# A change to a kernel

A Trainium2 kernel in raw Bass. Each change is traced through the code before it is run; then its result is given, and at the end why.

## The inputs

From the reference program:

~~~python
kernel_name = 'mk_gnn_resnorm_d4_gnn_r32_5a0b48'
~~~

The reference program's inputs, by name, type and shape:

~~~text
x: float32 [3125, 64]
src: int32 [53125]
dst: int32 [53125]
edge_attr_64: float32 [53125, 64]
edge_weight: float32 [53125]
edge_weight_n2: float32 [53125]
L0_gnn_W1: float32 [64, 256]
L0_gnn_a1_src: float32 [8, 32]
L0_gnn_a1_dst: float32 [8, 32]
L0_gnn_b1: float32 [256]
L0_gnn_W2: float32 [256, 64]
L0_gnn_a2_src: float32 [1, 64]
L0_gnn_a2_dst: float32 [1, 64]
L0_gnn_b2: float32 [64]
L1_gnn_Wn: float32 [64, 64]
L1_gnn_bn: float32 [64]
L1_gnn_We1: float32 [64, 64]
L1_gnn_be1: float32 [64]
L1_gnn_We2: float32 [64, 64]
L1_gnn_be2: float32 [64]
L1_gnn_Wc: float32 [64, 64]
L1_gnn_bc: float32 [64]
L1_gnn_Wp: float32 [64, 64]
L1_gnn_bp: float32 [64]
L2_gnn_l1_wq: float32 [64, 128]
L2_gnn_l1_bq: float32 [128]
L2_gnn_l1_wk: float32 [64, 128]
L2_gnn_l1_bk: float32 [128]
L2_gnn_l1_wv: float32 [64, 128]
L2_gnn_l1_bv: float32 [128]
L2_gnn_l1_ws: float32 [64, 64]
L2_gnn_l1_bs: float32 [64]
L2_gnn_l2_wq: float32 [64, 128]
L2_gnn_l2_bq: float32 [128]
L2_gnn_l2_wk: float32 [64, 128]
L2_gnn_l2_bk: float32 [128]
L2_gnn_l2_wv: float32 [64, 128]
L2_gnn_l2_bv: float32 [128]
L2_gnn_l2_ws: float32 [64, 64]
L2_gnn_l2_bs: float32 [64]
L3_gnn_W_low: float32 [64, 64]
L3_gnn_W_high: float32 [64, 64]
L3_gnn_W_mlp: float32 [64, 64]
L3_gnn_av_low: float32 [64, 1]
L3_gnn_av_high: float32 [64, 1]
L3_gnn_av_mlp: float32 [64, 1]
L3_gnn_att_vec: float32 [3, 3]
~~~

## The kernel

This version passes the check below. Parts that the changes do not touch are left out, as marked.

~~~python
from contextlib import ExitStack
import concourse.bass as bass
from concourse import mybir
P = 128
N, D, E = 3125, 64, 53125
KN = -(-N // P)
NPAD = KN * P
T = -(-E // P)
T += -T % 8
EPAD = T * P
G = 8
RING = 4
STEPS = T + KN - 1
S = STEPS + -STEPS % (G * RING)
NG = S // G
REAL = -(-STEPS // G)
HEAD_CHUNKS = [(lo, min(lo + 4, REAL)) for lo in range(0, REAL, 4)]
CHUNKS = [(0, 15), (15, 29), (29, 40), (40, 47), (47, 52), (52, REAL)]
C = 4
TP, SP = T // C, S // C
X1 = D + 1
U = X1 + 1
PER_BANK = 512 // U
HEADS, HID = 8, 32
BIG = 1e30
LOG2 = 0.6931471805599453
EPS = 1e-5
# ... lines 28 to 33 left out
AX = mybir.AxisListType.X
class Signal:
    def __init__(self, handle):
        self.sem, self.base = handle, 0
def build(nc, a, out):
    with ExitStack() as ctx:
        def sb(name, shape, dt=F32):
            return ctx.enter_context(nc.sbuf_tensor(name, shape, dt))
        def sem(name):
            return ctx.enter_context(nc.semaphore(name))
        ps = ctx.enter_context(nc.psum_tensor("ps", [P, 8, 512], F32))
        xs = sb("xs", [P, KN, X1])
        x_all = sb("x_all", [P, S * X1])
        arena = sb("arena", [P, 12800])
        score = sb("score", [P, S * HEADS])
        dsel = sb("dsel", [P, S])
        src_i = sb("src_i", [P, S], I32)
        step_i = sb("step_i", [2, S], I32)[0:1, :]
# ... lines 52 to 57 stand in the diff
        work = sb("work", [P, 6 * 512])
        oh_s, msg = work[:, 0:2 * 512], work[:, 2 * 512:6 * 512]
        wbuf = sb("wbuf", [P, 456])
        small = sb("small", [P, 6 * KN])
        def view(t, at, *shape):
            n = 1
            for k in shape:
                n *= k
            v = t[:, at:at + n]
            if len(shape) == 2:
                v = v.rearrange("p (a b) -> p a b", b=shape[1])
            if len(shape) == 3:
                v = v.rearrange("p (a b c) -> p a b c", b=shape[1], c=shape[2])
            return v
        xa = view(x_all, 0, S, X1)
        loaded = Signal(sem("loaded"))
        stored = Signal(sem("stored"))
        chain = Signal(sem("vector_chain"))
        to_act = Signal(sem("vector_for_scalar"))
        from_act = Signal(sem("scalar_for_vector"))
        to_pe = Signal(sem("vector_for_tensor"))
        from_pe = Signal(sem("tensor_for_vector"))
        pool_done = Signal(sem("pool_done"))
        turned = Signal(sem("turned"))
# ... lines 82 to 87 stand in the diff
            def __getitem__(self, ins):
                chain.base += 1
                ins.then_inc(chain.sem, 1)
                self.eng.wait_ge(chain.sem, chain.base)
        def hand(eng, signal):
            signal.base += 1
            eng.nop().then_inc(signal.sem, 1)
        def load(pairs):
            with nc.Block() as block:
                @block.sync
                def _(sp):
                    for dst, src in pairs:
                        sp.dma_start(dst, src).then_inc(loaded.sem, 16)
                        loaded.base += 16
                    sp.wait_ge(loaded.sem, loaded.base)
        def store(pairs):
            with nc.Block() as block:
                @block.sync
                def _(sp):
                    for dst, src in pairs:
                        sp.dma_start(dst, src).then_inc(stored.sem, 16)
                        stored.base += 16
                    sp.wait_ge(stored.sem, stored.base)
        def dense(sources, weights, dest):
            tensor, scalar, vector = dense_programs(sources, weights, dest)
            with nc.Block() as block:
                @block.tensor
                def _(pe):
                    tensor(pe)
                @block.scalar
                def _(act):
                    scalar(act)
# ... lines 120 to 129 stand in the diff
            def tensor(pe):
                def turn(n):
                    i, nj = blocks[n]
                    if n >= 2:
                        pe.wait_ge(turned_sb.sem, s0 + n - 1)
                    for m in range(M):
                        for j in range(nj):
                            last = nc.tensor.transpose(ps[0:K[m], 3 * (n % 2) + m, j * P:(j + 1) * P],
                                                       sources[m][:, i + j, :], ident[:, :])
                    last.then_inc(turned.sem, 1)
                def multiply(n):
                    i, nj = blocks[n]
                    pe.wait_ge(turned_sb.sem, s0 + n + 1)
                    if n >= 1:
                        pe.wait_ge(taken.sem, k0 + n)
# ... lines 145 to 150 left out
                    last.then_inc(product.sem, 1)
# ... lines 152 to 156 left out
            def scalar(act):
                for n, (i, nj) in enumerate(blocks):
                    act.wait_ge(turned.sem, t0 + n + 1)
                    if n >= 2:
                        act.wait_ge(product.sem, p0 + n - 1)
                    for m in range(M):
                        last = nc.scalar.copy(xT[0:K[m], n % 2, m, 0:nj * P],
                                              ps[0:K[m], 3 * (n % 2) + m, 0:nj * P])
                    last.then_inc(turned_sb.sem, 1)
            def vector(dve):
                for n, (i, nj) in enumerate(blocks):
                    dve.wait_ge(product.sem, p0 + n + 1)
# ... lines 169 to 175 stand in the diff
            product.base += len(blocks)
            taken.base += len(blocks)
            return tensor, scalar, vector
        def on_vector(steps, scalar=()):
            with nc.Block() as block:
                count = [0, 0]
                a0, r0 = to_act.base, from_act.base
                @block.vector
                def _(dve):
                    v = Vector(dve)
                    def ask():
                        count[0] += 1
                        dve.nop().then_inc(to_act.sem, 1)
                        dve.wait_ge(from_act.sem, r0 + count[0])
                    steps(v, ask)
                if scalar:
                    @block.scalar
                    def _(act):
                        for n, run in enumerate(scalar):
                            act.wait_ge(to_act.sem, a0 + n + 1)
                            run().then_inc(from_act.sem, 1)
                to_act.base += len(scalar)
                from_act.base += len(scalar)
        V = nc.vector
        def split(v, x, parts, by_column=False):
            width = x.shape[2]
# ... lines 202 to 206 left out
        def bc(ap, *shape):
            return ap.to_broadcast([ap.shape[0], *shape])
        def layernorm(y, scratch, dest):
            mean, var = small[:, 0:KN], small[:, KN:2 * KN]
            std, inv = small[:, 2 * KN:3 * KN], small[:, 3 * KN:4 * KN]
            def steps(v, ask):
# ... lines 213 to 263 left out
        def take_sums(dest, narrow=False):
# ... lines 265 to 273 left out
        def aggregate(weight, table):
            W = 2 * D
            acc = view(arena, 3584, KN, W)
            at = 3584 + KN * W
            oh, messages = view(arena, at, 2 * G, P), view(arena, at + 2 * G * P, 2 * G, W)
            ready, done = sem_take("messages_ready"), sem_take("batch_multiplied")
            onehot_ready = sem_take("onehots_ready")
            gathered = [sem_take("gathered") for _ in range(RING)]
            with nc.Block() as block:
                pool_gathers(block, table, gathered)
                @block.tensor
                def _(pe):
                    frame_sums(True)
                    for g in range(REAL):
                        blocks = load_steps(step_i, mybir.EngineType.PE, g * G, G)
                        pe.wait_ge(onehot_ready, g + 1)
                        pe.wait_ge(ready, g + 1)
# ... lines 291 to 295 left out
                def _(act):
                    for g in range(REAL):
# ... lines 298 to 300 left out
                        for j in range(G):
                            for h in range(2):
                                last = nc.scalar.activation(messages[:, g % 2 * G + j, h * D:(h + 1) * D], xa[:, g * G + j, 0:D], ACT.Copy,
                                                            scale=weight[:, g * G + j, h:h + 1])
                        last.then_inc(ready, 1)
                @block.vector
                def _(dve):
                    for g in range(REAL):
                        half = slice(g % 2 * G, (g % 2 + 1) * G)
                        if g >= 2:
                            dve.wait_ge(done, g - 1)
                        compare_steps(oh[:, half, :], g * G).then_inc(onehot_ready, 1)
# ... lines 313 to 320 stand in the diff
            RW = X1 if dot else W
            two = H < 8
            Q = 1 if two else 4
            HS = H // Q
            held = 40 if dot else REAL if two else 12
            xr = view(x_all, 0, held * G, RW)
# ... lines 327 to 331 left out
            sum_of = [halves[:, k % (2 if two else 1), :].rearrange("p (k w) -> p k w", w=W) for k in range(2)]
# ... lines 333 to 342 left out
            if dot:
                messages, prod = view(work, 0, 2, G, W), view(x_all, sums_at + 2 * KN * W, G, W)
# ... lines 345 to 348 left out
            rows = view(score, at, 3, S)[0:HS]
# ... lines 350 to 382 left out
            messages_ready, done, summed = sem_take("messages_ready"), sem_take("step_multiplied"), sem_take("step_summed")
            weights_in = sem_take("weights_taken")
# ... lines 385 to 390 left out
            def order():
# ... lines 392 to 422 left out
                    if g + 1 in ends:
                        yield "bend", ends.index(g + 1)
                        parts += [(ends.index(g + 1), k) for k in range(4)]
# ... lines 426 to 431 stand in the diff
                    for g in range(REAL):
                        if g >= 8:
                            pool.wait_ge(gathered[g % 8], 16 * G * (g // 8))
                        if g >= held:
                            pool.wait_ge(done, G * (g - held + 1))
# ... lines 437 to 443 left out
                def _(sp):
                    def load_T(g):
                        what = onehotT_dram[g] if dot else dst_dram[g * G:(g + 1) * G, :].rearrange("s e -> (s e)").partition_broadcast(P)
                        sp.dma_start(ohT[:, g % SLOTS, :], what).then_inc(ohT_in[g % SLOTS], 16)
                    def load_one(g):
                        sp.dma_start(oh[:, g % 2, :], onehot_dram[g]).then_inc(oh_in[g % 2], 16)
                    def load_flags(c):
                        lo, n = chunks[c][0] * G, (chunks[c][1] - chunks[c][0]) * G
                        for q in range(Q):
                            here = slice(q * n, (q + 1) * n)
                            for k, at in enumerate((flag_f, flag_b)):
                                sp.dma_start(at[here], flags_dram[k, lo:lo + n, :].unsqueeze(1).to_broadcast([n, HS, P])).then_inc(flags_in, 16)
                            for k, at in enumerate((in_first, in_last)):
                                sp.dma_start(at[here], flags_dram[k + 2, lo:lo + n, :]).then_inc(flags_in, 16)
                    for g in range(SLOTS):
                        load_T(g)
                    sp.dma_start(rows.rearrange("p n s -> p (n s)"), rows_dram[0:HS, :]).then_inc(rows_in, 16)
# ... lines 461 to 465 left out
                    for what, n in order():
# ... lines 467 to 480 left out
                        if what == "sums" and dot and n[0] + 2 < REAL:
                            sp.wait_ge(done, (n[0] + 1) * G)
                            load_one(n[0] + 2)
                        if what == "softmax" and n[1] == 3 and n[0] + 1 < len(chunks):
                            sp.wait_ge(flags_used, n[0] + 1)
# ... lines 486 to 491 stand in the diff
                        for k in range(2):
                            sp.wait_ge(oh_kept[k], 16 * len(range(k, REAL, 2)))
                @block.tensor
                def _(pe):
# ... lines 496 to 515 left out
                    def softmax(c, k):
                        lo, hi = chunks[c][0] * G, chunks[c][1] * G
# ... lines 518 to 553 left out
                    def sums(s):
# ... lines 555 to 558 left out
                        if s in starts and s:
                            pe.wait_ge(weights_in, starts.index(s) + 1)
# ... lines 561 to 563 left out
                        if two:
                            pe.wait_ge(messages_ready, s + 1)
                        for j in range(G):
                            n = s * G + j
                            if not two:
                                pe.wait_ge(messages_ready, n + 1)
                            if n >= BANKS:
                                pe.wait_ge(summed, n + 2 - BANKS)
                            row = messages[:, s % 2, j, :] if dot else xr[:, n % (held * G), :]
# ... lines 573 to 577 left out
                    if first is not None:
                        first[0](pe)
                        pe.wait_ge(parted, 1)
                    for what, n in order():
                        if what == "scores":
                            scores(n)
                        if what == "softmax":
# ... lines 585 to 590 stand in the diff
                        act.wait_ge(ohT_in[g % SLOTS], 16 * (g // SLOTS + 1))
                        nc.scalar.activation(ohT[:, g % SLOTS, :], ohT[:, g % SLOTS, :], ACT.Abs, bias=minus_lane[:, :]).then_inc(measured, 1)
                        act.wait_ge(measured, count_measured())
                        nc.scalar.activation(ohT[:, g % SLOTS, :], ohT[:, g % SLOTS, :], ACT.Relu, bias=1.0, scale=-1.0).then_inc(ohT_made, 1)
# ... lines 595 to 598 left out
                    def onehots(s):
                        if s >= 2:
                            act.wait_ge(done, (s - 1) * G)
                        for j in range(G):
                            last = nc.scalar.activation(oh[:, s % 2, j * P:(j + 1) * P], lane[:, :], ACT.Abs,
                                                        bias=dsel[:, s * G + j:s * G + j + 1], scale=-1.0)
                        last.then_inc(measured, 1)
                        act.wait_ge(measured, count_measured())
                        nc.scalar.activation(oh[:, s % 2, :], oh[:, s % 2, :], ACT.Relu, bias=1.0, scale=-1.0).then_inc(oh_made, 1)
                    def both_heads(s):
                        c = [k for k, (lo, hi) in enumerate(chunks) if lo <= s < hi][0]
                        act.wait_ge(weights_in, c + 1)
                        if s >= 2:
                            act.wait_ge(done, (s - 1) * G)
                        for j in range(G):
                            n = s * G + j
                            for h in range(2):
# ... lines 616 to 621 stand in the diff
                            act.wait_ge(scores_out, c + 1)
                            nc.scalar.copy(scT[0:m].rearrange("p h e -> p (h e)"), ps[0:m, SOFT, 0:HS * P]).then_inc(scores_in, 1)
                        if k == 3:
# ... lines 625 to 629 left out
                    if first is not None:
                        first[1](act)
                    for what, n in order():
                        if what == "scores" and not dot:
# ... lines 634 to 647 stand in the diff
                    def here(g):
                        return xr[:, g % held * G:(g % held + 1) * G, :]
                    def scores(g):
                        dve.wait_ge(given, g + 1)
                        dve.wait_ge(gathered[g % 8], 16 * G * (g // 8 + 1))
                        if not dot:
                            at = here(g)[:, :, F:F + H]
# ... lines 655 to 668 left out
                    def reduce(g):
                        dve.wait_ge(multiplied, g + 1)
                        V.tensor_reduce(sc[:, g * G:(g + 1) * G, :].rearrange("p g h -> p (g h)"),
                                        prod.rearrange("p g (h x) -> p (g h) x", h=H), AX, ALU.add).then_inc(scored, 1)
                    def softmax(c, k):
                        lo, hi = chunks[c][0] * G, chunks[c][1] * G
# ... lines 675 to 721 left out
                        if k == 3:
# ... lines 723 to 735 left out
                            V.tensor_tensor(scT[0:m], scT[0:m], bwd[0:m], ALU.subtract).then_inc(centred, 1)
                            if not dot:
                                V.tensor_tensor(fwd[0:m], bwd[0:m], is_last[0:m].unsqueeze(1).to_broadcast([m, HS, P]), ALU.mult).then_inc(top_ready, 1)
                            dve.nop().then_inc(flags_used, 1)
                        if k == 4:
# ... lines 741 to 751 left out
                            dve.nop().then_inc(weights_in, 1)
                    def onehots(s):
                        if s >= 2:
                            dve.wait_ge(done, (s - 1) * G)
                            if keep:
                                dve.wait_ge(oh_kept[s % 2], 16 * (s // 2))
                        compare_steps(oh[:, s % 2, :].rearrange("p (j e) -> p j e", j=G), s * G).then_inc(oh_made, 1)
# ... lines 759 to 769 stand in the diff
                        V.tensor_tensor(at, at, row[:, F:F + H].unsqueeze(2).to_broadcast([P, H, hid]), ALU.mult).then_inc(messages_ready, 1)
                    scaled = [0]
                    def scale_up_to(n, last):
                        while not two and scaled[0] <= min(n, last):
                            scale_step(scaled[0])
                            scaled[0] += 1
                    def sums(s, ahead, blocks):
# ... lines 777 to 793 left out
                        for j in range(G):
# ... lines 795 to 798 left out
                            at = sum_of[n % 2][:, bass.ds(blocks[j], 1), :].rearrange("p a w -> p (a w)")
                            V.tensor_tensor(at, at, ps[:, STEP_BANK + n % BANKS, 0:W], ALU.add).then_inc(summed, 1)
                            if j == 3 and ahead is not None:
# ... lines 802 to 808 stand in the diff
                        beside.vector(dve)
                    V.memset(factors, 1.0)
                    V.memset(halves, 0.0).then_inc(summed, 1)
                    if dot:
                        v[V.memset(xr[:, :, D:X1], 1.0)]
                    blocks = load_steps(step_i, mybir.EngineType.DVE, 0, G)
                    for what, n in order():
# ... lines 816 to 821 left out
                        if what == "softmax":
                            softmax(n[0], n[1] + 1)
                        if what == "messages":
                            messages_of(n)
                        if what == "sums":
                            sums(*n, blocks)
                            if n[0] + 1 < REAL:
# ... lines 829 to 834 stand in the diff
            F = row.shape[2]
            none, tot = view(work_at, 0, KN, H), view(work_at, KN * H, KN, H)
            pair = view(work_at, 2 * KN * H, 2, KN, H)
            sums, den, top = acc[:, :, 0:F], acc[:, :, F:F + H], acc[:, :, F + H:F + 2 * H]
# ... lines 839 to 844 stand in the diff
                v[V.tensor_tensor(tot, top, own, ALU.max)]
                v[V.tensor_tensor(pair[:, 0], top, tot, ALU.subtract)]
                v[V.tensor_tensor(pair[:, 1], own, tot, ALU.subtract)]
                ask()
# ... lines 849 to 858 left out
        def order_edges(raw_i, next_i, raw_f, rows, ea_sorted, raw_sorted):
            NB = -(-NPAD // 512)
# ... lines 861 to 865 left out
            idx_i, spare, none, spare_2 = (view(x_all, at + 3 + n, 1).bitcast(I32) for n in range(4))
            places = view(x_all, at + 4 * P + 2 * T, 4 * T).bitcast(I32)
            spare_f = view(x_all, at + 8, 1)
            row, features = view(x_all, at + P, D + 4), view(x_all, at + 2 * P, P)[0:D]
# ... lines 870 to 874 left out
                def _(pool):
                    pool.iota(node_no, [[1, NPAD]], base=0, channel_multiplier=0, allow_small_or_imprecise_dtypes=True)
                    pool.iota(before, [[-1, P]], base=0, channel_multiplier=1, allow_small_or_imprecise_dtypes=True)
                @block.tensor
                def _(pe):
                    pe.wait_ge(flagged, 1)
                    nc.tensor.matmul(ps[:, 0, 0:1], ones, base, start=True, stop=True).then_inc(count_in, 1)
# ... lines 882 to 901 left out
                def _(sp):
                    with if_unsorted(sp):
                        sp.dma_start(ew_in, a["ew"]).then_inc(ea_in, 16)
                        with sp.Fori(0, T) as t:
                            sp.wait_ge(tile_done, t + 1)
                            sp.dma_start(features, a["ea"][bass.ds(t, 1), :, :].rearrange("a d e -> (a d) e")).then_inc(ea_in, 16)
# ... lines 908 to 1012 left out
                def _(pe):
                    with if_unsorted(pe):
                        with pe.Fori(0, T) as t:
                            pe.wait_ge(row_in, t * 16 + 16)
                            nc.tensor.matmul(ps[:, 1, 0:P], ident[:, :], ident[:, :], start=True, stop=True)
                            nc.tensor.transpose(ps[0:D, 0, 0:P], row[:, 0:D], ident[:, :]).then_inc(turned_out, 1)
                @block.vector
                def _(dve):
                    with if_unsorted(dve):
                        with dve.Fori(0, T) as t:
                            dve.wait_ge(turned_out, t + 1)
                            V.tensor_copy(features, ps[0:D, 0, 0:P]).then_inc(features_ready, 1)
                        dve.wait_ge(row_in, 16 * T + 16)
                        V.tensor_copy(raw_f.rearrange("p b t -> p t b"), raw_sorted[:, :, 0:2])
# ... lines 1027 to 1032 left out
        F = HEADS * HID
# ... lines 1034 to 1037 left out
        fill_ready, weights_in = sem_take("fill_ready"), sem_take("first_weights_in")
# ... lines 1039 to 1065 left out
            def _(dve):
                v = Vector(dve)
                V.memset(next_i, NPAD).then_inc(fill_ready, 1)
                V.memset(zeros, 0.0)
                V.memset(xs[:, :, D:X1], 1.0)
                dve.wait_ge(weights_in, 48)
                v[V.tensor_tensor(t1, att1, W1[:, 0:F].unsqueeze(1).to_broadcast([D, 2, F]), ALU.mult)]
                V.tensor_reduce(W1[:, F:F + 2 * HEADS], t1.rearrange("p a (h c) -> p (a h) c", c=HID), AX, ALU.add)
        pool_done.base += 1
        flags_dram = nc.dram_tensor("flags", (4, S, P), F32).ap()
        dst_dram = nc.dram_tensor("dst_in_block", (S, P), BF16).ap()
        rows_dram = nc.dram_tensor("rows", (HEADS, 3 * S), F32).ap()
        tiles_dram = nc.dram_tensor("tiles", (1, S), I32).ap()
        ew_dram = nc.dram_tensor("ew_by_step", (P, S, 2), F32).ap()
        table0 = nc.dram_tensor("table0", (NPAD, HEADS * HID + HEADS), F32).ap()
# ... lines 1081 to 1097 left out
        rows = view(x_all, 9700, 3, S)[0:HEADS]
# ... lines 1099 to 1107 left out
        batches = [(i, min(4, KN - i)) for i in range(0, KN, 4)]
# ... lines 1109 to 1212 left out
                def turn(n):
                    i, nj = batches[n]
                    if n >= 2:
                        pe.wait_ge(nodes_in, n - 1)
                    for j in range(nj):
                        last = nc.tensor.transpose(ps[0:D, 4 + n % 2, j * P:(j + 1) * P], xs[:, i + j, 0:D], ident[:, :])
                    last.then_inc(nodes_turned, 1)
# ... lines 1220 to 1282 left out
            def vector(dve):
                dve.wait_ge(ew_turned, 1)
                V.tensor_copy(ewT.rearrange("p (b c) e -> p b (c e)", b=2), ps[0:TP, 0:2, :]).then_inc(ewT_in, 1)
                dve.wait_ge(ew_out, 1)
                V.tensor_copy(ew_step.rearrange("p s h -> p h s"), ps[:, 2:4, 0:S]).then_inc(ew_taken, 1)
            @staticmethod
            def sync(sp):
                sp.wait_ge(ew_taken, 1)
                sp.dma_start(ew_dram, ew_step).then_inc(stored.sem, 16)
                stored.base += 16
                sp.wait_ge(stored.sem, stored.base)
        def table(name, width):
            return nc.dram_tensor(name, (NPAD, width), F32).ap()
        def rows_of(t):
            return t.rearrange("(k p) d -> p k d", p=P)
        xw = xs[:, :, 0:D]
        node = [view(x_all, n * KN * D, KN, D) for n in range(8)]
        wide_x = view(x_all, 8 * KN * D, KN, 4 * D)
        onehot_dram = nc.dram_tensor("onehots", (REAL, P, G * P), F32).ap()
        onehotT_dram = nc.dram_tensor("onehots_turned", (REAL, P, G * P), BF16).ap()
        acc = attend(table0, HEADS, tab0, HID, HEAD_CHUNKS, beside=EdgeWeights)
# ... lines 1304 to 1316 left out
        def steps(v, ask):
            for n in range(2):
                v[V.tensor_tensor(t2[:, n, :].rearrange("p (m c) -> p m c", m=2), W2a[:, :, 0:D],
                                  att2[:, n:n + 1, :].to_broadcast([P, 2, D]), ALU.mult)]
                v[V.tensor_reduce(W2a[:, :, D + n], t2[:, n, :].rearrange("p (m c) -> p m c", m=2), AX, ALU.add)]
        on_vector(steps)
        neg = view(x_all, 0, KN, 256)
        def steps(v, ask):
            v[V.tensor_tensor(h1, h1, b1.unsqueeze(1).to_broadcast([P, KN, 256]), ALU.add)]
            v[V.tensor_scalar(neg, h1, 0.0, None, ALU.min)]
            ask()
            v[V.tensor_scalar(h1, h1, 0.0, -1.0, ALU.max, ALU.add)]
            v[V.tensor_tensor(h1, h1, neg, ALU.add)]
# ... lines 1330 to 1335 left out
        def steps(v, ask):
            v[V.tensor_copy(row1, h2[:, :, 0:X1])]
            v[V.tensor_copy(b2_keep, b2)]
            v[V.tensor_tensor(own1, h2[:, :, D:X1], h2[:, :, X1:X1 + 1], ALU.add)]
            v[V.scalar_tensor_tensor(out=own1, in0=own1, scalar=0.2, in1=own1, op0=ALU.mult, op1=ALU.max)]
            split(v, h2[:, :, X1:X1 + 1], tab1, by_column=True)
# ... lines 1342 to 1344 left out
        acc = attend(table1, 1, tab1, D, CHUNKS, keep=True)
# ... lines 1346 to 1350 left out
        def steps(v, ask):
            v[V.tensor_tensor(y, y, b2_keep.unsqueeze(1).to_broadcast([P, KN, D]), ALU.add)]
            v[V.tensor_tensor(y, y, xw, ALU.add)]
# ... lines 1354 to 1360 left out
        def steps(v, ask):
            v[V.memset(We1, 0.0)]
            v[V.memset(wbuf[:, 7 * D + 1:7 * D + 2], 0.5)]
# ... lines 1364 to 1374 left out
        acc = view(arena, 0, KN, X1)
# ... lines 1376 to 1381 left out
        ea_in, hid = [sem_take("edge_features") for _ in range(2)], sem_take("hidden_product")
# ... lines 1383 to 1388 left out
        with nc.Block() as block:
# ... lines 1390 to 1470 left out
            def _(dve):
# ... lines 1472 to 1480 left out
                def body(g, r, slot):
# ... lines 1482 to 1493 left out
                    if inside(g):
                        dve.wait_ge(filt, g + 1)
                        V.tensor_tensor(z2.rearrange("p (b g d) -> p b g d", b=2, d=D),
                                        ps[:, 6:8, 0:4 * D].rearrange("p b (g d) -> p b g d", d=D),
                                        be2.unsqueeze(1).unsqueeze(1).to_broadcast([P, 2, G // 2, D]), ALU.add).then_inc(z_ready, 1)
# ... lines 1499 to 1509 left out
        def steps(v, ask):
            v[V.memset(acc[:, :, D:X1], 1.0)]
# ... lines 1512 to 1517 left out
        def steps(v, ask):
            ask()
            ask()
            ask()
            ask()
            v[V.memset(u[:, :, D:X1], 1.0)]
            v[V.scalar_tensor_tensor(out=uu, in0=w, scalar=-LOG2, in1=zz, op0=ALU.add, op1=ALU.add)]
        on_vector(steps, [lambda: nc.scalar.activation(w, zz, ACT.Relu), lambda: nc.scalar.activation(zz, zz, ACT.Abs),
                          lambda: nc.scalar.activation(zz, zz, ACT.Exp, scale=-1.0),
# ... lines 1527 to 1595 stand in the diff
        dense([acc, xw], [Wlh, Wm], h_all)
        feats = small[:, 0:3 * KN].rearrange("p (n k) -> p n k", n=3)
        logits = small[:, 3 * KN:6 * KN].rearrange("p (n k) -> p n k", n=3)
        extra = view(msg, 0, 2, KN)
        y = node[3]
        def steps(v, ask):
# ... lines 1602 to 1645 left out
    arrays["ew"] = np.ascontiguousarray(np.stack([tiles(i["edge_weight"]), tiles(i["edge_weight_n2"])], 1))
# ... lines 1647 to 1674 left out
~~~

## The check

Each version is built for the chip and then run in the instruction-level simulator with its race detector on. The run must end, and the outputs must be finite and agree with the reference within bounds. A version can fail by a data race, a semaphore race, a deadlock, NaN or inf, wrong values, a read of memory that it has not written, or a refusal by the build. The simulator fills memory that was never written with NaN and refuses most reads of bytes that still belong to an earlier tile.

## Change 1, to the kernel above

~~~diff
--- before.py
+++ after.py
@@ -52,6 +52,7 @@
         place_i = sb("place_i", [2, S], I32)[0:1, :]
         unsorted = sb("unsorted", [P, 1], I32)
         minus_lane = sb("minus_lane", [P, 1])
+        has_edges = sb("has_edges", [P, KN])
         zeros = sb("zeros", [2, P])[0:1, :]
         ident = sb("ident", [P, P])
         lane = sb("lane", [P, P])
@@ -82,6 +83,8 @@
         turned_sb = Signal(sem("turned_sb"))
         product = Signal(sem("product"))
         taken = Signal(sem("taken"))
+        normed = Signal(sem("sums_normalised"))
+        finished = Signal(sem("nodes_finished"))
         class Vector:
             def __init__(self, eng):
                 self.eng = eng
@@ -120,10 +123,10 @@
                 @block.vector
                 def _(dve):
                     vector(dve)
-        def dense_programs(sources, weights, dest):
+        def dense_programs(sources, weights, dest, take=None):
             K = [s.shape[2] for s in sources]
             M = len(sources)
-            width = dest.shape[2]
+            width = weights[0].shape[1] if dest is None else dest.shape[2]
             blocks = [(i, min(4, KN - i)) for i in range(0, KN, 4)]
             xT = view(x_all, S * X1 - 2 * 3 * 512, 2, 3, 512)
             t0, s0, p0, k0 = turned.base, turned_sb.base, product.base, taken.base
@@ -169,7 +172,10 @@
                     for b in range(-(-nj // 2)):
                         c = min(2, nj - 2 * b)
                         got = ps[:, 6 + b, :].rearrange("p (c n) -> p c n", c=2)[:, 0:c, 0:width]
-                        last = nc.vector.tensor_copy(dest[:, i + 2 * b:i + 2 * b + c, :], got)
+                        if take is not None:
+                            last = take(i + 2 * b, c, got)
+                        else:
+                            last = nc.vector.tensor_copy(dest[:, i + 2 * b:i + 2 * b + c, :], got)
                     last.then_inc(taken.sem, 1)
             turned.base += len(blocks)
             turned_sb.base += len(blocks)
@@ -313,8 +319,9 @@
                     dve.wait_ge(done, REAL + 1)
                     take_sums(acc)
             return acc
-        def attend(table, H, tab, hid, chunks, first=None, keep=False, beside=None):
+        def attend(table, H, tab, hid, chunks, first=None, keep=False, beside=None, last=None):
             dot = hid is None
+            table_taken = taken.base
             F = 2 * X1 if dot else H * hid
             W = F if dot else F + 2 * H
             width = D if dot else F + H
@@ -426,6 +433,7 @@
                 while queue:
                     yield from next_sum()
             starts = [lo for lo, _ in chunks]
+            ending = last(sum_of) if last is not None else None
             with nc.Block() as block:
                 @block.gpsimd
                 def _(pool):
@@ -486,6 +494,8 @@
                             load_flags(n[0] + 1)
                     if beside is not None:
                         beside.sync(sp)
+                    if ending is not None:
+                        ending[3](sp)
                     if keep:
                         for k in range(SLOTS):
                             sp.wait_ge(ohT_kept[k], 16 * len(range(k, REAL, SLOTS)))
@@ -585,6 +595,8 @@
                             softmax(*n)
                         if what == "sums":
                             sums(n[0])
+                    if ending is not None:
+                        ending[0](pe)
                 @block.scalar
                 def _(act):
                     def turned_onehots(g):
@@ -616,6 +628,13 @@
                                 last = nc.scalar.activation(messages[:, s % 2, j, h * X1:(h + 1) * X1], xr[:, n % (held * G), :], ACT.Copy,
                                                             scale=sc[:, n, h:h + 1])
                         last.then_inc(messages_ready, 1)
+                    def one_head(s):
+                        c = [k for k, (lo, hi) in enumerate(chunks) if lo <= s < hi][0]
+                        act.wait_ge(weights_in, c + 1)
+                        for j in range(G):
+                            row = xr[:, (s * G + j) % (held * G), :]
+                            last = nc.scalar.activation(row[:, 0:F], row[:, 0:F], ACT.Copy, scale=row[:, F:F + 1])
+                        last.then_inc(messages_ready, 1)
                     def softmax(c, k):
                         m = (chunks[c][1] - chunks[c][0]) * G * Q
                         if k == 0:
@@ -634,14 +653,20 @@
                             turned_onehots(n)
                         if what == "messages" and dot:
                             both_heads(n)
+                        if what == "messages" and two and not dot:
+                            one_head(n)
                         if what == "sums" and dot and n[1] is not None:
                             both_heads(n[1])
+                        if what == "sums" and two and not dot and n[1] is not None:
+                            one_head(n[1])
                         if what == "messages" and not two:
                             onehots(n)
                         if what == "sums" and not two and n[1] is not None:
                             onehots(n[1])
                         if what == "softmax":
                             softmax(*n)
+                    if ending is not None:
+                        ending[1](act)
                 @block.vector
                 def _(dve):
                     v = Vector(dve)
@@ -759,11 +784,6 @@
                     def messages_of(s):
                         if two and not dot:
                             onehots(s)
-                        if two and not dot:
-                            for j in range(G):
-                                at = here(s)[:, j, 0:F]
-                                last = V.tensor_scalar(at, at, here(s)[:, j, F:F + 1], None, ALU.mult)
-                            last.then_inc(messages_ready, 1)
                     def scale_step(n):
                         row = xr[:, n % (held * G), :]
                         at = row[:, 0:F].rearrange("p (h c) -> p h c", h=H)
@@ -802,7 +822,7 @@
                                 messages_of(ahead)
                     if first is not None:
                         first[2](dve)
-                        dve.wait_ge(taken.sem, taken.base)
+                        dve.wait_ge(taken.sem, table_taken)
                         split(v, tab, parts)
                         dve.nop().then_inc(parted, 1)
                     if beside is not None:
@@ -829,6 +849,9 @@
                                 blocks = load_steps(step_i, mybir.EngineType.DVE, (n[0] + 1) * G, G)
                     if two:
                         dve.wait_ge(summed, REAL * G + 1)
+                    if ending is not None:
+                        ending[2](dve)
+                    elif two:
                         V.tensor_tensor(sum_of[0], sum_of[0], sum_of[1], ALU.add)
             return sum_of[0]
         def add_self_loop(H, acc, own, row, dest, work_at):
@@ -839,6 +862,8 @@
             sums4, row4, dest4 = (x.rearrange("p k (h c) -> p k h c", h=H) for x in (sums, row, dest))
             def steps(v, ask):
                 v[V.tensor_scalar(none, den, 0.0, None, ALU.is_gt)]
+                if H == 1:
+                    V.tensor_copy(has_edges[:, :], none[:, :, 0])
                 v[V.tensor_tensor(top, top, none, ALU.mult)]
                 v[V.tensor_scalar(none, none, -1.0, BIG, ALU.add, ALU.mult)]
                 v[V.tensor_tensor(top, top, none, ALU.add)]
@@ -1527,69 +1552,196 @@
                           lambda: nc.scalar.activation(zz, zz, ACT.Ln, bias=1.0)])
         y = node[3]
         dense([u], [Wp], y)
-        def steps(v, ask):
-            v[V.tensor_tensor(y, y, xw, ALU.add)]
-        on_vector(steps)
+        table3, table4, table5 = table("table3", D), table("table4", D), table("table5", D)
+        state = view(arena, 11175, KN, X1)
+        own_weights = [view(arena, 9661 + n * 386, 386) for n in range(2)]
+        q_rows, k_rows = ([view(x_all, 20000 + (2 * n + m) * 2 * X1, 2, X1)[0:D] for n in range(2)] for m in range(2))
+        Wlh, Wm = wbuf[:, 0:3 * D], wbuf[0:D, 3 * D:6 * D]
+        att = wbuf[:, 6 * D:6 * D + 9]
+        av = view(score, 2 * S, 3, D)
+        ew = view(score, 0, S, 2)
+        with nc.Block() as block:
+            @block.sync
+            def _(sp):
+                for n in range(2):
+                    l = f"L2_l{n + 1}_"
+                    for dst, src in ((q_rows[n], a[l + "q"]), (k_rows[n], a[l + "k"]),
+                                     (own_weights[n][0:X1, 2 * X1:2 * X1 + D], a[l + "s"]),
+                                     (own_weights[n][0:D, 194:194 + D], a[l + "v"][0:D, 0:D]),
+                                     (own_weights[n][D:P, 194:194 + D], a[l + "v"][0:D, D:2 * D]),
+                                     (own_weights[n][:, 258:258 + 2 * D], a[l + "v"][D, :].partition_broadcast(P))):
+                        sp.dma_start(dst, src).then_inc(loaded.sem, 16)
+                        loaded.base += 16
+            @block.tensor
+            def _(pe):
+                pe.wait_ge(loaded.sem, loaded.base)
+                for n in range(2):
+                    for h in range(2):
+                        last = nc.tensor.matmul(ps[0:X1, n, h * X1:(h + 1) * X1], q_rows[n][:, h, :], k_rows[n][:, h, :],
+                                                start=True, stop=True)
+                last.then_inc(from_pe.sem, 1)
+            @block.vector
+            def _(dve):
+                v = Vector(dve)
+                v[V.tensor_tensor(y, y, xw, ALU.add)]
+                V.memset(state[:, :, D:X1], 1.0)
+                v[V.memset(wbuf[:, 0:6 * D], 0.0)]
+                dve.wait_ge(loaded.sem, loaded.base)
+                dve.wait_ge(from_pe.sem, from_pe.base + 1)
+                for n in range(2):
+                    V.tensor_scalar(own_weights[n][0:X1, 0:2 * X1], ps[0:X1, n, 0:2 * X1], 0.125, None, ALU.mult)
+                    V.tensor_scalar(own_weights[n][:, 194:194 + D], own_weights[n][:, 194:194 + D], 0.5, None, ALU.mult)
+                    bv = own_weights[n][:, 258:258 + 2 * D]
+                    v[V.tensor_tensor(bv[:, 0:D], bv[:, 0:D], bv[:, D:2 * D], ALU.add)]
+                    v[V.tensor_scalar(bv[:, 0:D], bv[:, 0:D], 0.5, None, ALU.mult)]
+        from_pe.base += 1
         layernorm(y, node[4], xw)
-        table3, table4 = table("table3", D), table("table4", D)
-        state = view(arena, 11175, KN, X1)
+        with nc.Block() as block:
+            @block.sync
+            def _(sp):
+                for dst, src in ((Wlh[0:D, 0:D], a["L3_gnn_W_low"]), (Wlh[D:P, D:2 * D], a["L3_gnn_W_high"]),
+                                 (Wm[:, 2 * D:3 * D], a["L3_gnn_W_mlp"]), (att, a["L3_gnn_att_vec"].partition_broadcast(P))):
+                    sp.dma_start(dst, src).then_inc(loaded.sem, 16)
+                    loaded.base += 16
+                sp.dma_start(rows_of(table3), xw).then_inc(stored.sem, 16)
+                stored.base += 16
+                sp.wait_ge(stored.sem, stored.base)
+                sp.wait_ge(loaded.sem, loaded.base)
+        batches = [(i, min(4, KN - i)) for i in range(0, KN, 4)]
+        class Ending:
+            def __init__(self, n, sum_of):
+                self.n, self.sum_of = n, sum_of
+                self.weights = own_weights[n][:, 194:194 + D]
+                self.agg = view(x_all, 0, KN, 2 * D)
+                self.rows_T = view(x_all, 4000, 2, 512)
+                self.y, self.squares = view(x_all, 6000, KN, D), view(x_all, 8000, KN, D)
+                self.mean, self.var, self.std, self.inv = (small[:, k * KN:(k + 1) * KN] for k in range(4))
+                self.normed, self.turned, self.turned_sb = normed.base, turned.base, turned_sb.base
+                self.product, self.taken, self.finished = product.base, taken.base, finished.base
+                self.to_act, self.from_act = to_act.base, from_act.base
+                for signal in (normed, turned, turned_sb, product, taken, finished):
+                    signal.base += len(batches)
+                if n == 1:
+                    to_act.base += len(batches)
+                    from_act.base += len(batches)
+            def tensor(self, pe):
+                def turn(b):
+                    i, nj = batches[b]
+                    pe.wait_ge(normed.sem, self.normed + b + 1)
+                    if b >= 2:
+                        pe.wait_ge(turned_sb.sem, self.turned_sb + b - 1)
+                    for j in range(nj):
+                        last = nc.tensor.transpose(ps[:, b % 2, j * P:(j + 1) * P], self.agg[:, i + j, :], ident[:, :])
+                    last.then_inc(turned.sem, 1)
+                turn(0)
+                for b, (i, nj) in enumerate(batches):
+                    if b + 1 < len(batches):
+                        turn(b + 1)
+                    pe.wait_ge(turned_sb.sem, self.turned_sb + b + 1)
+                    if b >= 2:
+                        pe.wait_ge(taken.sem, self.taken + b - 1)
+                    for j in range(nj):
+                        last = nc.tensor.matmul(ps[:, 2 + b % 2, j * D:(j + 1) * D], self.rows_T[:, b % 2, j * P:(j + 1) * P], self.weights,
+                                                start=True, stop=True)
+                    last.then_inc(product.sem, 1)
+            def scalar(self, act):
+                def root(b):
+                    i, nj = batches[b]
+                    act.wait_ge(to_act.sem, self.to_act + b + 1)
+                    nc.scalar.activation(self.std[:, i:i + nj], self.var[:, i:i + nj], ACT.Sqrt).then_inc(from_act.sem, 1)
+                for b, (i, nj) in enumerate(batches):
+                    act.wait_ge(turned.sem, self.turned + b + 1)
+                    if b >= 2:
+                        act.wait_ge(product.sem, self.product + b - 1)
+                    nc.scalar.copy(self.rows_T[:, b % 2, 0:nj * P], ps[:, b % 2, 0:nj * P]).then_inc(turned_sb.sem, 1)
+                    if self.n == 1 and b >= 2:
+                        root(b - 2)
+                if self.n == 1:
+                    root(len(batches) - 2)
+                    root(len(batches) - 1)
+            def vector(self, dve):
+                v = Vector(dve)
+                def normalise(b):
+                    i, nj = batches[b]
+                    sums = self.sum_of[0][:, i:i + nj, :]
+                    v[V.tensor_tensor(sums, sums, self.sum_of[1][:, i:i + nj, :], ALU.add)]
+                    sums = sums.rearrange("p k (h x) -> p k h x", h=2)
+                    inv = small[:, 100:100 + 2 * nj].rearrange("p (k h) -> p k h", h=2)
+                    v[V.tensor_scalar(inv, sums[:, :, :, D], 1e-16, None, ALU.add)]
+                    v[V.reciprocal(inv, inv)]
+                    V.tensor_tensor(self.agg[:, i:i + nj, :].rearrange("p k (h x) -> p k h x", h=2), sums[:, :, :, 0:D],
+                                    inv.unsqueeze(3).to_broadcast([P, nj, 2, D]), ALU.mult).then_inc(normed.sem, 1)
+                    dve.wait_ge(normed.sem, self.normed + b + 1)
+                def take(b):
+                    i, nj = batches[b]
+                    dve.wait_ge(product.sem, self.product + b + 1)
+                    got = ps[:, 2 + b % 2, 0:nj * D].rearrange("p (k d) -> p k d", d=D)
+                    at, old = slice(i, i + nj), state[:, i:i + nj, 0:D]
+                    if self.n == 0:
+                        V.tensor_tensor(old, old, got, ALU.add).then_inc(taken.sem, 1)
+                        return
+                    y, squares = self.y[:, at, :], self.squares[:, at, :]
+                    V.tensor_tensor(y, old, got, ALU.add).then_inc(taken.sem, 1)
+                    dve.wait_ge(taken.sem, self.taken + b + 1)
+                    v[V.tensor_reduce(self.mean[:, at], y, AX, ALU.add)]
+                    v[V.tensor_scalar(self.mean[:, at], self.mean[:, at], 1.0 / D, None, ALU.mult)]
+                    v[V.tensor_tensor(y, y, bc(self.mean[:, at].unsqueeze(2), nj, D), ALU.subtract)]
+                    v[V.tensor_tensor(squares, y, y, ALU.mult)]
+                    v[V.tensor_reduce(self.var[:, at], squares, AX, ALU.add)]
+                    V.tensor_scalar(self.var[:, at], self.var[:, at], 1.0 / D, EPS, ALU.mult, ALU.add).then_inc(to_act.sem, 1)
+                def scale(b):
+                    i, nj = batches[b]
+                    at = slice(i, i + nj)
+                    dve.wait_ge(from_act.sem, self.from_act + b + 1)
+                    v[V.reciprocal(self.inv[:, at], self.std[:, at])]
+                    V.tensor_tensor(xw[:, at, :], self.y[:, at, :], bc(self.inv[:, at].unsqueeze(2), nj, D), ALU.mult).then_inc(finished.sem, 1)
+                normalise(0)
+                normalise(1)
+                for b in range(len(batches)):
+                    if b + 2 < len(batches):
+                        normalise(b + 2)
+                    take(b)
+                    if self.n == 1 and b:
+                        scale(b - 1)
+                if self.n == 1:
+                    scale(len(batches) - 1)
+            def sync(self, sp):
+                if self.n == 1:
+                    sp.wait_ge(normed.sem, self.normed + 1)
+                    for dst, src in [(ew, ew_dram)] + [(av[:, k, :], a[f"L3_gnn_av_{m}"].partition_broadcast(P))
+                                                       for k, m in enumerate(("low", "high", "mlp"))]:
+                        sp.dma_start(dst, src).then_inc(loaded.sem, 16)
+                        loaded.base += 16
+                ready, rows, to = (taken, state, table4) if self.n == 0 else (finished, xs, table5)
+                first = self.taken if self.n == 0 else self.finished
+                for b, (i, nj) in enumerate(batches):
+                    sp.wait_ge(ready.sem, first + b + 1)
+                    sp.dma_start(rows_of(to)[:, i:i + nj, :], rows[:, i:i + nj, 0:D]).then_inc(stored.sem, 16)
+                    stored.base += 16
+                sp.wait_ge(stored.sem, stored.base)
+                sp.wait_ge(loaded.sem, loaded.base)
+            def programs(self):
+                return self.tensor, self.scalar, self.vector, self.sync
         recycle()
         for n, (tab_dram, cur) in enumerate(((table3, xs[:, :, :]), (table4, state))):
-            l = f"L2_l{n + 1}_"
-            qT, kT = (view(x_all, m * 2 * X1, 2, X1)[0:D] for m in range(2))
-            kq = wbuf[0:X1, 0:2 * X1]
-            wv = wbuf[0:X1, 2 * X1:2 * X1 + 2 * D]
-            ws = wbuf[0:X1, 2 * X1 + 2 * D:2 * X1 + 3 * D]
-            load([(qT, a[l + "q"]), (kT, a[l + "k"]), (wv, a[l + "v"]), (ws, a[l + "s"])])
-            with nc.Block() as block:
-                @block.tensor
-                def _(pe):
-                    for h in range(2):
-                        last = nc.tensor.matmul(ps[0:X1, 0, h * X1:(h + 1) * X1], qT[:, h, :], kT[:, h, :], start=True, stop=True)
-                    last.then_inc(from_pe.sem, 1)
-                @block.vector
-                def _(dve):
-                    dve.wait_ge(from_pe.sem, from_pe.base + 1)
-                    V.tensor_scalar(kq, ps[0:X1, 0, 0:2 * X1], 0.125, None, ALU.mult)
-                    V.tensor_scalar(wv, wv, 0.5, None, ALU.mult)
-            from_pe.base += 1
             tab = view(arena, 0, KN, 2 * X1)
-            store([(rows_of(tab_dram), cur[:, :, 0:D])])
-            acc = attend(tab_dram, 2, tab, None, CHUNKS, dense_programs([cur], [kq], tab))
+            bias = own_weights[n][:, 258:258 + D]
+            def take(i, c, got):
+                V.tensor_copy(tab[:, i:i + c, :], got[:, :, 0:2 * X1])
+                for k in range(c):
+                    last = V.scalar_tensor_tensor(out=state[:, i + k, 0:D], in0=bias, scalar=has_edges[:, i + k:i + k + 1],
+                                                  in1=got[:, k, 2 * X1:2 * X1 + D], op0=ALU.mult, op1=ALU.add)
+                return last
+            tensor, scalar, vector = dense_programs([cur], [own_weights[n][0:X1, 0:2 * X1 + D]], None, take)
+            base_taken = taken.base
+            def table_and_base(dve):
+                vector(dve)
+                if n == 1:
+                    dve.wait_ge(taken.sem, base_taken)
+                    Vector(dve)[V.tensor_tensor(state[:, :, 0:D], state[:, :, 0:D], xw, ALU.add)]
+            attend(tab_dram, 2, tab, None, CHUNKS, (tensor, scalar, table_and_base),
+                   last=lambda sum_of: Ending(n, sum_of).programs())
             recycle()
-            agg = view(x_all, 0, KN, 2 * X1)
-            def steps(v, ask):
-                sums = acc.rearrange("p k (h x) -> p k h x", h=2)
-                inv = small[:, 0:2 * KN].rearrange("p (k h) -> p k h", h=2)
-                v[V.tensor_scalar(inv, sums[:, :, :, D], 1e-16, None, ALU.add)]
-                v[V.reciprocal(inv, inv)]
-                v[V.tensor_tensor(agg.rearrange("p k (h x) -> p k h x", h=2), sums,
-                                  inv.unsqueeze(3).to_broadcast([P, KN, 2, X1]), ALU.mult)]
-            on_vector(steps)
-            y = node[4]
-            dense([agg[:, :, 0:X1], agg[:, :, X1:2 * X1], cur], [wv[:, 0:D], wv[:, D:2 * D], ws], y)
-            if n == 0:
-                def steps(v, ask):
-                    v[V.memset(state, 1.0)]
-                    v[V.tensor_copy(state[:, :, 0:D], y)]
-                on_vector(steps)
-        def steps(v, ask):
-            v[V.tensor_tensor(y, y, xw, ALU.add)]
-        on_vector(steps)
-        layernorm(y, node[5], xw)
-        Wlh, Wm = wbuf[:, 0:3 * D], wbuf[0:D, 3 * D:6 * D]
-        av = view(score, 2 * S, 3, D)
-        att = wbuf[:, 6 * D:6 * D + 9]
-        ew = view(score, 0, S, 2)
-        def steps(v, ask):
-            v[V.memset(wbuf[:, 0:6 * D], 0.0)]
-        on_vector(steps)
-        load([(Wlh[0:D, 0:D], a["L3_gnn_W_low"]), (Wlh[D:P, D:2 * D], a["L3_gnn_W_high"]),
-              (Wm[:, 2 * D:3 * D], a["L3_gnn_W_mlp"]), (ew, ew_dram),
-              (att, a["L3_gnn_att_vec"].partition_broadcast(P))]
-             + [(av[:, n, :], a[f"L3_gnn_av_{m}"].partition_broadcast(P)) for n, m in enumerate(("low", "high", "mlp"))])
-        table5 = table("table5", D)
-        store([(rows_of(table5), xw)])
         acc = aggregate(ew, table5)
         h_all = view(x_all, 5 * KN * D, KN, 3 * D)
         hs = [h_all[:, :, n * D:(n + 1) * D] for n in range(3)]
~~~

### Trace

1. Hunks in diff order.
- `has_edges`: a new SBUF tensor, [P, 25] fp32.
- `normed`, `finished`: two new `Signal`s, base 0.
- `dense_programs`: gains `take`; `dest` may be None; width comes from the weights.
- `attend`: gains `last`; `table_taken` replaces `taken.base` in the wait before `split`; the four `ending` programs are appended to sync, tensor, scalar and vector.
- Layer of H = 1: `one_head` on ScalarE replaces the VectorE scaling in `messages_of`.
- `add_self_loop`: copies `none` to `has_edges`.
- Main body: a weight-preparation block, `own_weights` in `arena` 9661..10433, an early load of `Wlh`, `Wm`, `att`, a store to `table3`, class `Ending`, and a rewritten two-layer loop.

2. Sizes. N = 3125 gives KN = 25; T = 416, STEPS = 440, S = 448, REAL = 55. SBUF bytes: 116480 (`x_all`) + 51200 + 6500 + 14336 + 4 x 1792 + 4 + 4 + 100 + 512 + 512 + 512 + 12288 + 1824 + 600 = 212040. The Trainium skill's SBUF page gives about 208 KiB usable, which is 212992. Padding of a few dozen bytes still fits. Any `sb` call in left-out lines is unseen.

3. `dense_programs` with `take`. The weights are `own_weights[n][0:X1, 0:2 * X1 + D]`, width 194, inside the 256-column half of a bank. `take` copies columns 0:130 to `tab` and forms `bias * has_edges + got`. Only `in1` is in PSUM, so the one-PSUM-input rule holds. For n = 1, `cur` is `state` and `take` overwrites `state` in place. Block n is written only after `product` n, which follows `turned_sb` n and `turned` n, so that block's transpose has finished reading. The in-place write is ordered.

4. Could `table_taken` be captured at the wrong moment? `dense_programs` runs before `attend` and does `taken.base += len(blocks)`; `table_taken = taken.base` comes next, and only later does `last(sum_of)` raise the base again. The value is the table's last increment, as needed.

5. `has_edges`. `none` was just written under the chain wait; the copy reads it, then `top * none` runs with a chain wait before `none` is rewritten. The value is 1 where `den > 0`, which is what the bias row of the old `wv` produced through `sums[..., D] * inv`. That agrees with the old arithmetic.

6. `one_head`. It waits on `weights_in` for the chunk, scales each row by its column F in place, and increments `messages_ready` once per s. PE waits for `s + 1` when `two`. With `held = REAL` no row slot is reused. Scores in column F are written by VectorE before `weights_in`. The increment count stays one per group.

7. The preparation block. Sync issues 12 DMAs, and `loaded.base` is raised by 192 before the tensor and vector functions read it. PE reads `q_rows` and `k_rows` (20000..20520 of `x_all`) after that wait; DVE waits on both `loaded` and `from_pe`. `y` is at 4800..6400, which is disjoint. Whether arena 9661..10433 stays untouched inside `attend` depends on left-out lines, so nothing is concluded there.

8. `Ending` memory for n = 0. `agg` is 0..3200, `rows_T` 4000..5024, `y` 6000..7600, `squares` 8000..9600, all within the gathered rows 0..20800. DVE enters after `dve.wait_ge(summed, REAL * G + 1)`, so those rows have been consumed. `small` is used to 100, plus 100..108. Banks: transposes in 0 and 1, products in 2 and 3. Seven batches. For b = 2, `turn` waits for `turned_sb` 1 (batch 0 copied out), and the matmul waits for `taken` 1. For b = 6 the waits are 5 and 5. The rings close.

9. `Ending` semaphores for n = 0, counted. `normed` gets 7 increments from `normalise`; `turned` 7; `turned_sb` 7; `product` 7; `taken` 7, by `V.tensor_tensor(old, old, got, ALU.add).then_inc(taken.sem, 1)`. The constructor runs `for signal in (normed, turned, turned_sb, product, taken, finished): signal.base += len(batches)`. Does `finished` also get 7 increments? Its only increment is the last line of `scale`, and `scale` is called under `if self.n == 1 and b` and `if self.n == 1`. In layer 0 it is never called. So after layer 0 `finished.base` is 7 while the semaphore is 0. The other conditional pair, `to_act` and `from_act`, is raised only under `if n == 1`; `finished` is not in that branch.

10. Layer 0 itself never waits on `finished`: its sync uses `(taken, state, table4)` with `first = self.taken`. At b = 0 it waits for one new `taken`, at b = 6 for seven, all delivered. Layer 0 completes.

11. Layer 1. The constructor sets `self.finished = finished.base`, which is 7. Vector: `scale(0)` runs in trip b = 1, up to `scale(6)` after the loop, each incrementing once, so the semaphore goes from 0 to 7. Sync: `ready` is `finished` and `first` is `self.finished`, so `sp.wait_ge(ready.sem, first + b + 1)` asks for 8 at b = 0 (and 14 at b = 6). The semaphore stops at 7. SP never issues the first store to `table5`, and the block never ends.

12. Could something repair the gap? `recycle()` is called between the layers and its body is left out, but `finished` is made by `sem(...)` and not by `sem_take`. Nothing printed increments it or alters its base elsewhere. Clearing the semaphore would leave it at 0, the same count. The gap stands.

13. Remaining places, briefly. In layer 1, root(b) waits `to_act` b + 1, incremented once per `take`, 7 in all, and `from_act` matches. ACT reaches root(b - 2) only after `turned` b, and DVE runs `normalise(b + 2)` before `take(b)`, with `scale(b - 1)` after it. At trip b = 1 `scale(0)` needs root(0), which needs batch 2 turned; `normalise(2)` was done at trip 0, and PE's turn(2) comes in its trip 1, after product 0. No cycle there. The `ew` and `av` loads wait for `normed`, after all scores are consumed.

14. Weighing. Unseen arena overlap is only possible; the `finished` count is certain on every schedule: SP waits for 8 on a semaphore that can reach only 7. Forecast: the layer-1 `attend` block hangs on the sync engine at its first `table5` store.

Verdict before the run: it deadlocks (chance of passing: 3 in 100).

### Result

The version deadlocked.

~~~text
DeadlockException: Deadlock detected!
simulate(): machine quiescent with 5 timeline(s) still parked — deadlock:
  The program has branches, so an instruction said to be still to come may never run.
  Core 0: SP is stuck at I-64808 (DMACopy, kernel.py:1719): nodes_finished (Sem113) is 7 and must be >= 8. Everything found on this core that adds to it has run; DVE I-84933 (TensorTensor, kernel.py:1697) is the last in program order.
  Core 0: PL is stuck at I-84948 (EventSemaphore, just before kernel.py:249): barrier_Pool_Activation_PE_DVE_SP_gather (Sem96) is 3 and must be >= 4. SP I-84945 (Drain, just after kernel.py:1719) would add 1, but comes 9 instructions after I-64808, where SP is stuck; 24 more instructions would add to it.
  Core 0: PE is stuck at I-84942 (EventSemaphore, just after kernel.py:1644): barrier_Pool_Activation_PE_DVE_SP_release (Sem97) is 0 and must be >= 1. PL I-84949 (EventSemaphore, just before kernel.py:249) would add 4, but comes 1 instruction after I-84948, where PL is stuck; 6 more instructions would add to it.
  Core 0: ACT is stuck at I-84940 (EventSemaphore, just after kernel.py:1651): barrier_Pool_Activation_PE_DVE_SP_release (Sem97) is 0 and must be >= 1. PL I-84949 (EventSemaphore, just before kernel.py:249) would add 4, but comes 1 instruction after I-84948, where PL is stuck; 6 more instructions would add to it.
  ... the rest is left out
~~~

## Trying a fix

Steps 9 to 11 found this fault: SP, stuck at I-64808, needs `nodes_finished` (Sem113) at 8 but it holds 7, with every adder run. The base must rise only in the layer that calls `scale`, so `finished` belongs under `if n == 1:`.

~~~diff
--- before.py
+++ after.py
@@ -1620,9 +1620,10 @@
                 self.product, self.taken, self.finished = product.base, taken.base, finished.base
                 self.to_act, self.from_act = to_act.base, from_act.base
-                for signal in (normed, turned, turned_sb, product, taken, finished):
+                for signal in (normed, turned, turned_sb, product, taken):
                     signal.base += len(batches)
                 if n == 1:
                     to_act.base += len(batches)
                     from_act.base += len(batches)
+                    finished.base += len(batches)
             def tensor(self, pe):
                 def turn(b):
~~~

Layer 1 now captures a base of 0, so SP waits for 1 to 7, which the seven `scale` calls supply. The other counts stay as they were, and the other engines had already reached the closing barrier. The risk is what the hang hid: wrong values from unseen overlaps in `arena` or `wbuf`, or a race in the `table5` stores or in `aggregate`. That risk looks small. Chance of passing: 86 in 100.

The patched version passed the check.

The run confirms that, with `finished.base` left alone in layer 0, layer 1 ends and the later stages agree with the reference in the simulator; the patched version was not run on a chip. The patch cures the fault: SP still waits for each batch's own `scale`. It gives up no overlap and no part of the change. `Ending` increments the other signals in the tuple seven times in each of the two layers.

## Why change 1 failed

The deciding rule comes from the code: a base from which a later wait counts may rise only by increments that are really issued and that can arrive without that wait being passed first.

Before the change no such count existed here. The nodes were written by `layernorm`, and `store([(rows_of(table5), xw)])` ran in a later block of its own, whose wait counted the DMAs it issued.

A chip would hang too (not run): the Trainium skill's page on hangs lists unsatisfiable semaphore waits as a cause.

The trace in hindsight. The forecast before the first run was right. Steps 9 and 11 decided it, by counting each signal's increments per layer and carrying the surplus into the next wait; both hold.

Step 12 rested on the left-out body of `recycle()`; the message lists no further increment to come. Step 6 took the VectorE write of column F from left-out lines, and step 7 left the overlap in `arena` open. The failing run does not settle either by values; the patched version keeps those lines and its outputs agreed in the simulator.

To carry over. Where a class tracks expected semaphore counts for several layers, check for each layer that every `base` it raises is matched by increments that layer really issues, above all when the increment sits under a condition such as `self.n == 1`.
